# Tail of the up-projection re-ordered and the output stores split over the SP and ACT queues

A Trainium2 kernel in raw Bass, reviewed for correctness before it was run.

## The reference

~~~python
import numpy as np
import jax
import jax.numpy as jnp
def _softmax(x, axis=-1):
    return jax.nn.softmax(x, axis=axis)
def _gelu(x):
    return jax.nn.gelu(x, approximate=True)
def _silu(x):
    return jax.nn.silu(x)
def _sigmoid(x):
    return jax.nn.sigmoid(x)
def _layernorm(x, axis=-1, eps=1e-05):
    m = jnp.mean(x, axis=axis, keepdims=True)
    v = jnp.var(x, axis=axis, keepdims=True)
    return (x - m) / jnp.sqrt(v + eps)
def _scatter_add(tgt, idx, src, axis=0):
    return tgt.at[idx].add(src)
def _segment_sum(src, seg, n):
    return jax.ops.segment_sum(src, seg, n)
kernel_name = 'mk_cond_seq_d1_seqx_r2_d9a2a7'
def setup_inputs(seed: int=0):
    np.random.seed(seed)
    _w = jnp.asarray
    def _rec_inputs():
        import jax
        import jax.numpy as jnp
        _rk = jax.random.key(seed)
        x = -0.000125 + 0.9999 * jax.random.normal(jax.random.fold_in(_rk, 1), (4, 1024, 512), jnp.float32)
        _lenS = 1024 - jax.random.randint(jax.random.fold_in(_rk, 7), (4,), 0, max(1, 1024 // 4) + 1, jnp.int32)
        _lenS2 = 1024 - jax.random.randint(jax.random.fold_in(_rk, 8), (4,), 0, max(1, 1024 // 4) + 1, jnp.int32)
        cond_256 = 0.0061147 + 1.02565 * jax.random.normal(jax.random.fold_in(_rk, 11), (4, 128), jnp.float32)
        return (x, cond_256)
    x, cond_256 = _rec_inputs()
    def _L0_cond_setup():
        import jax, jax.numpy as jnp
        import numpy as np
        DIM = 512
        BN = 128
        H = 128
        DELTA_SCALE = 0.1
        key = jax.random.key(seed)
        ks = jax.random.split(key, 10)
        B, L = (16, 1024)
        def init(k, shape, fan_in):
            bound = 1.0 / np.sqrt(fan_in)
            return jax.random.uniform(k, shape, jnp.float32, -bound, bound)
        return {'x': jax.random.normal(ks[0], (B, L, DIM), jnp.float32), 'h_lang': jax.random.normal(ks[1], (B, H), jnp.float32), 'Wd': init(ks[2], (BN, DIM), DIM), 'bd': init(ks[3], (BN,), DIM), 'Wu': init(ks[4], (DIM, BN), BN), 'bu': init(ks[5], (DIM,), BN), 'Wdd': init(ks[6], (BN * DIM, H), H), 'bdd': init(ks[7], (BN * DIM,), H), 'Wdu': init(ks[8], (DIM * BN, H), H), 'bdu': init(ks[9], (DIM * BN,), H)}
    _L0_cond_all = _L0_cond_setup()
    _L0_cond_in = {k: v for k, v in _L0_cond_all.items() if k in ('Wd', 'bd', 'Wu', 'bu', 'Wdd', 'bdd', 'Wdu', 'bdu')}
    del _L0_cond_all
    return {'x': x, 'cond_256': cond_256, 'L0_cond_Wd': _L0_cond_in['Wd'], 'L0_cond_bd': _L0_cond_in['bd'], 'L0_cond_Wu': _L0_cond_in['Wu'], 'L0_cond_bu': _L0_cond_in['bu'], 'L0_cond_Wdd': _L0_cond_in['Wdd'], 'L0_cond_bdd': _L0_cond_in['bdd'], 'L0_cond_Wdu': _L0_cond_in['Wdu'], 'L0_cond_bdu': _L0_cond_in['bdu']}
def reference(x, cond_256, L0_cond_Wd, L0_cond_bd, L0_cond_Wu, L0_cond_bu, L0_cond_Wdd, L0_cond_bdd, L0_cond_Wdu, L0_cond_bdu):
    import jax
    import jax.numpy as jnp
    def _L0_cond_ref(x, h_lang, Wd, bd, Wu, bu, Wdd, bdd, Wdu, bdu):
        import jax, jax.numpy as jnp
        import numpy as np
        DIM = 512
        BN = 128
        H = 128
        DELTA_SCALE = 0.1
        B, L, D = x.shape
        dWd = ((h_lang @ Wdd.T + bdd) * DELTA_SCALE).reshape(B, BN, D)
        dWu = ((h_lang @ Wdu.T + bdu) * DELTA_SCALE).reshape(B, D, BN)
        Wd_b = Wd + dWd
        Wu_b = Wu + dWu
        down = jax.nn.relu(jnp.einsum('bld,bnd->bln', x, Wd_b) + bd)
        up = jnp.einsum('bln,bdn->bld', down, Wu_b) + bu
        return x + up
    x = _L0_cond_ref(x, cond_256, L0_cond_Wd, L0_cond_bd, L0_cond_Wu, L0_cond_bu, L0_cond_Wdd, L0_cond_bdd, L0_cond_Wdu, L0_cond_bdu)
    return x
_drawn_inputs = setup_inputs
def setup_inputs(seed=0):
    import zlib
    import numpy as np
    out = dict(_drawn_inputs(seed))
    spreads = {}
    factors = {'L0_cond_bd': 4.991}
    for name, (base, spread) in spreads.items():
        noise = np.random.default_rng([zlib.crc32(name.encode()), seed]).standard_normal(out[name].shape)
        drawn = base * np.exp(spread * noise) if base else spread * noise
        out[name] = jnp.asarray(drawn.astype(out[name].dtype))
    for name, factor in factors.items():
        out[name] = (out[name] * factor).astype(out[name].dtype)
    return out
~~~

## The kernel before

This version passed the check below.

~~~python
from contextlib import ExitStack
import concourse.bass as bass
from concourse import mybir
P = 128
QUAD = 32
B, L, D, N, H = 4, 1024, 512, 128, 128
DELTA_SCALE = 0.1
K = 16
CHUNK_ROWS = P * K
R = H // QUAD
Q = P // QUAD
COLS = K * QUAD
SLOTS = 4
CHUNKS = D * N // CHUNK_ROWS
GROUPS = CHUNKS // SLOTS
TURN_CHUNKS = 2 * SLOTS
TURNS = CHUNKS // TURN_CHUNKS
SQ = SLOTS * Q
PART = SQ * B
PAIR = 2
TILE = 32
FILL = PAIR * (TILE + Q * B)
FILL_STEP = TILE + Q * B
ORDER = (0, 2, 1, 3)
W_RING = 4
T_RING = 4
T_RING_U = 6
C = D // P
I = L // P
UNIT_I = 2
DOWN_UNITS = B * I // UNIT_I
BATCH_UNITS = I // UNIT_I
BANK_C = 2
BANK_RING = 4
X_PIECES = [(b, slice(i, i + 4)) for b in range(B) for i in range(0, I, 4)][:-1]
X_PIECES += [(B - 1, slice(i, i + UNIT_I)) for i in range(I - 4, I, UNIT_I)]
PIECE_OF = [j // 2 for j in range(DOWN_UNITS - 1)] + [len(X_PIECES) - 1]
XT_RING = 3
HALF = D // 2
QD = D // 4
EARLY = 2
UNITS = [(b, i, 4, q * QD, QD) for q in range(2) for b in range(EARLY) for i in range(0, I, 4)]
UNITS += [(b, i, 2, 0, HALF) for b in range(EARLY, B) for i in range(0, I, 2)][:-1]
UNITS += [(b, i, 4, 2 * QD, QD) for b in range(EARLY) for i in range(0, I, 4)]
UNITS += [(2, 0, 4, 2 * QD, QD), (2, 4, 2, 2 * QD, QD), (2, 6, 2, 2 * QD, QD), (3, 0, 4, 2 * QD, QD)]
UNITS += [(0, 0, 2, 3 * QD, QD), (0, 2, 2, 3 * QD, QD), (0, 4, 4, 3 * QD, QD)]
UNITS += [(b, i, 4, 3 * QD, QD) for b in range(1, B) for i in range(0, I, 4)][:-1]
UNITS += [(B - 1, I - 4, 2, HALF, HALF), (B - 1, I - 2, 2, 0, HALF), (B - 1, I - 2, 2, HALF, HALF)]
UP_UNITS = len(UNITS)
BANK_COLS = 2 * HALF
POOL_UNITS = 23
UP_RING = 3
TURN_AT = {0: 2, 1: 3, 2: 4, 3: 5, 4: 6, 5: 7, 8: 8, 9: 9, 10: 10, 11: 11, 12: 12, 13: 13, 17: 14}
DOWN_AT = {0: 1, 1: 2, 2: 3, 3: 4, 4: 5, 5: 6, 6: 7, 9: 8, 10: 9, 11: 10, 12: 11, 13: 12, 15: 13, 18: 14}
LAST_DOWN = DOWN_UNITS - 1
assert list(TURN_AT.values()) == list(range(2, LAST_DOWN))
assert list(DOWN_AT.values()) == list(range(1, LAST_DOWN))
UP_COUNT = {8: 1, 9: 1, 14: 2, 16: 1, 19: 2, 20: 2, 21: 1, 22: 2, 23: 1, 24: 2, 25: 1, 26: 1, 27: 2, 28: 2}
UP_AT, UP_BEFORE_LAST = {}, 0
for _t, _n in UP_COUNT.items():
    UP_AT[_t] = list(range(UP_BEFORE_LAST, UP_BEFORE_LAST + _n))
    UP_BEFORE_LAST += _n
UP_BEFORE_SUM = UP_BEFORE_LAST + 1
UP_BEFORE_DOWN = UP_BEFORE_SUM + 4
assert UP_BEFORE_SUM < POOL_UNITS <= UP_BEFORE_DOWN
BANK_USE = [("x", m) for m in range(4)]
for _t in range(CHUNKS):
    if _t in TURN_AT:
        BANK_USE += [("x", 2 * TURN_AT[_t]), ("x", 2 * TURN_AT[_t] + 1)]
    BANK_USE += [("up", e) for e in UP_AT.get(_t, ())]
BANK_USE += [("up", e) for e in range(UP_BEFORE_LAST, UP_BEFORE_SUM)]
BANK_USE += [("x", 2 * LAST_DOWN), ("x", 2 * LAST_DOWN + 1)]
BANK_USE += [("up", e) for e in range(UP_BEFORE_SUM, UP_UNITS)]
USE_OF = {use: k for k, use in enumerate(BANK_USE)}
X_LOAD_AT = {0: 0, 2: 1, 4: 2, 6: 3, 10: 4, 12: 5, 14: 6, 18: 7}
STORES = [(b, slice(0, I), slice(0, HALF)) for b in range(B - 1)] + [(B - 1, slice(0, I - 2), slice(0, HALF))]
STORES += [(0, slice(i, i + 2), slice(HALF, D)) for i in range(0, 4, 2)] + [(0, slice(4, I), slice(HALF, D))]
STORES += [(b, slice(i, i + 4), slice(HALF, D)) for b in range(1, B) for i in range(0, I, 4)][:-1]
STORES += [(B - 1, slice(I - 2, I), slice(0, HALF))]
STORES += [(B - 1, slice(i, i + 2), slice(HALF, D)) for i in range(I - 4, I, 2)]
LAST_PARTS = 2
def later(count, back):
    return not isinstance(count, int) or count >= back
def hyper_adapter(nc, x, cond, Wd, bd, Wu, bu, Wdd, bdd, Wdu, bdu, out):
    fp32 = mybir.dt.float32
    ALU = mybir.AluOpType
    ACT = mybir.ActivationFunctionType
    wdd_chunks = Wdd.rearrange("(c p k) h -> c p (k h)", p=P, k=K)
    wdu_chunks = Wdu.rearrange("(c p k) h -> c p (k h)", p=P, k=K)
    x_rows = x.rearrange("b (p i) d -> b p i d", p=P)
    out_rows = out.rearrange("b (p i) d -> b p i d", p=P)
    ctx = ExitStack()
    with ctx:
        def sb(name, shape, dt=fp32):
            return ctx.enter_context(nc.sbuf_tensor(name, shape, dt))
        def pb(name, shape, dt=fp32):
            return ctx.enter_context(nc.psum_tensor(name, shape, dt))
        def sem(name):
            return ctx.enter_context(nc.semaphore(name))
        xs = sb("xs", [P, B, I, D])
        w = sb("w", [P, W_RING, K * H])
        wt = sb("wt", [P, T_RING_U, R, COLS])
        g_rows = sb("g_rows", [P, 2, COLS])
        wd_b = sb("wd_b", [P, C, B, N])
        wu_b = sb("wu_b", [P, B, D])
        down = sb("down", [P, B, I, P])
        xt = sb("xt", [P, XT_RING, C, UNIT_I * P])
        up_s = sb("up_s", [P, UP_RING, 2 * HALF])
        base_d = sb("base_d", [P, D])
        fold = sb("fold", [P, PART])
        base_u = sb("base_u", [P, D])
        st = sb("st", [P, R, FILL])
        ident = sb("ident", [P, P])
        bu_all = sb("bu_all", [P, D])
        bd_col = sb("bd_col", [P, 1])
        h32 = sb("h32", [P, R, B])
        cond_rows = xt[0:B, 0, 0, 0:H].rearrange("b (r i) -> b r i", i=QUAD)
        cond_rep = xt[0:B, 0, 1:3, :].rearrange("b c (r q i) -> b (c r) q i", q=Q, i=QUAD)
        nat = [down[:, b, 0:C, :] for b in range(B)]
        bdd_nat = nat[1].rearrange("p c n -> p (c n)")
        wu_nat, bdu_nat = nat[2], nat[3]
        bu_row, ones = up_s[0:1, 0, 0:D], up_s[0:1, 1, 0:P]
        bd_row = up_s[0:1, 2, 0:N]
        gt_s = base_d[:].rearrange("p (c n) -> p c n", c=C)
        acc = [pb(f"acc{n}", [P, COLS]) for n in range(2)]
        gt = pb("gt", [P, C, P])
        dn = pb("dn", [P, UNIT_I * P])
        bank = [pb(f"bank{n}", [P, BANK_COLS]) for n in range(BANK_RING)]
        cond_loaded = sem("cond_loaded")
        bias_loaded = sem("bias_loaded")
        base_d_loaded = sem("base_d_loaded")
        base_u_loaded = sem("base_u_loaded")
        w_loaded = [sem(f"w_loaded{n}") for n in range(W_RING)]
        x_loaded = [sem(f"x_loaded{h}") for h in range(len(X_PIECES))]
        ident_zeroed = sem("ident_zeroed")
        ident_ready = sem("ident_ready")
        st_zeroed = sem("st_zeroed")
        cond_spread = sem("cond_spread")
        cond_turned = sem("cond_turned")
        h_copied = sem("h_copied")
        st_ready = sem("st_ready")
        base_d_summed = sem("base_d_summed")
        base_u_summed = sem("base_u_summed")
        fold_ready = sem("fold_ready")
        base_turned = sem("base_turned")
        base_ready = sem("base_ready")
        ones_ready = sem("ones_ready")
        bias_spread = sem("bias_spread")
        bu_ready = sem("bu_ready")
        bd_ready = sem("bd_ready")
        wt_ready = sem("wt_ready")
        pair_summed = sem("pair_summed")
        g_ready = sem("g_ready")
        g_turned = sem("g_turned")
        part1_added = sem("part1_added")
        last_added = sem("last_added")
        group_ready = sem("group_ready")
        gt_copied = sem("gt_copied")
        parts_added = sem("parts_added")
        group_added = sem("group_added")
        x_turned = sem("x_turned")
        x_copied = sem("x_copied")
        down_summed = sem("down_summed")
        down_ready = sem("down_ready")
        bu_added = sem("bu_added")
        up_summed = sem("up_summed")
        up_copied = sem("up_copied")
        pool_final = sem("pool_final")
        dve_final = sem("dve_final")
        out_stored = sem("out_stored")
        block = ctx.enter_context(nc.Block())
        def unit_at(e):
            b, i0, rows, c0, cols = UNITS[e]
            return b, slice(i0, i0 + rows), slice(c0, c0 + cols)
        def bank_of(kind, n):
            return bank[USE_OF[kind, n] % BANK_RING]
        def unit_x(e):
            b, rows, cols = unit_at(e)
            return xs[:, b, rows, cols]
        def unit_size(e):
            _, rows, cols = unit_at(e)
            return (rows.stop - rows.start) * (cols.stop - cols.start)
        def unit_sums(e, bank_or_copy):
            b, rows, cols = unit_at(e)
            return bank_or_copy[:, 0:unit_size(e)].rearrange("p (i d) -> p i d", d=cols.stop - cols.start)
        @block.sync
        def _(sp):
            def load_chunk(c, chunk, slot):
                if later(c, W_RING):
                    sp.wait_ge(wt_ready, c - W_RING + 1)
                sp.dma_start(w[:, slot, :], chunk).then_inc(w_loaded[slot], 16)
            def load_x(h):
                b, i = X_PIECES[h]
                sp.dma_start(xs[:, b, i], x_rows[b, :, i]).then_inc(x_loaded[h], 16)
            def turn(it):
                for u in range(TURN_CHUNKS):
                    c = TURN_CHUNKS * it + u
                    load_chunk(c, wdd_chunks[TURN_CHUNKS * it + u // SLOTS * SLOTS + ORDER[u % SLOTS]],
                               u % W_RING)
                    if u == 1 and isinstance(it, int):
                        load_base_d()
                    if u == 3 and isinstance(it, int):
                        load_base_u()
            def store(b, rows, cols):
                inside = [e for e in range(UP_UNITS) if unit_at(e)[0] == b
                          and rows.start <= unit_at(e)[1].start < rows.stop
                          and cols.start <= unit_at(e)[2].start < cols.stop]
                if min(inside) < POOL_UNITS:
                    sp.wait_ge(pool_final, max(e for e in inside if e < POOL_UNITS) + 1)
                if max(inside) >= POOL_UNITS:
                    sp.wait_ge(dve_final, max(inside) - POOL_UNITS + 1)
                sp.dma_start(out_rows[b, :, rows, cols], xs[:, b, rows, cols]).then_inc(out_stored, 16)
            def load_base_d():
                sp.dma_start(base_d[:], Wd).then_inc(base_d_loaded, 16)
                sp.dma_start(bdd_nat, bdd.rearrange("(n d) -> n d", d=D)).then_inc(base_d_loaded, 16)
            def load_base_u():
                sp.dma_start(wu_nat, Wu.rearrange("(d c) n -> d c n", c=C)).then_inc(base_u_loaded, 16)
                sp.dma_start(bdu_nat, bdu.rearrange("(d c n) -> d c n", c=C, n=N)).then_inc(base_u_loaded, 16)
            turn(0)
            with sp.Fori(1, TURNS) as it:
                turn(it)
            for t in range(CHUNKS):
                if t in X_LOAD_AT:
                    load_x(X_LOAD_AT[t])
                load_chunk(CHUNKS + t, wdu_chunks[t // SLOTS * SLOTS + ORDER[t % SLOTS]], t % W_RING)
            load_x(len(X_PIECES) - 1)
            stores = 0
            for b, rows, cols in STORES:
                store(b, rows, cols)
                stores += 1
            sp.wait_ge(out_stored, 16 * stores)
        @block.vector
        def _(dve):
            dve.wait_ge(cond_loaded, 16)
            nc.vector.tensor_copy(cond_rep, cond_rows.unsqueeze(2).to_broadcast([B, R, Q, QUAD])
                                  ).then_inc(cond_spread, 1)
            dve.wait_ge(cond_turned, 1)
            nc.vector.tensor_copy(h32[:], gt[:, 0, 0:R * B].rearrange("p (r b) -> p r b", b=B)
                                  ).then_inc(h_copied, 1)
            dve.wait_ge(h_copied, 1)
            dve.wait_ge(st_zeroed, 1)
            for q in range(Q):
                rows = slice(QUAD * q, QUAD * (q + 1))
                place = st[rows].rearrange("p r (s z) -> p r s z", z=FILL_STEP)[:, :, :, q * B:(q + 1) * B]
                nc.vector.tensor_copy(place, h32[rows].unsqueeze(2).to_broadcast([QUAD, R, PAIR, B])
                                      ).then_inc(st_ready, 1)
            def transpose(slot, tslot, loaded, summed):
                dve.wait_ge(w_loaded[slot], loaded)
                if summed is not None:
                    dve.wait_ge(pair_summed, summed)
                nc.vector.transpose(wt[:, tslot].rearrange("p r (k j) -> p k r j", j=QUAD),
                                    w[:, slot, :].rearrange("p (k r h) -> p k r h", r=R, h=QUAD)
                                    ).then_inc(wt_ready, 1)
            def add_last_group():
                g, d = 2 * GROUPS - 1, slice(D - D // GROUPS, D)
                total = wu_b[:, :, d].rearrange("p b (s c) -> p c s b", c=C)
                base = base_u[:, d].rearrange("p (s c) -> p c s", c=C)
                parts = gt[:].rearrange("p c (a s b) -> p c a s b", s=SQ, b=B)
                dve.wait_ge(g_turned, g + 1)
                nc.vector.tensor_tensor(total, parts[:, :, 1], base.unsqueeze(3).to_broadcast([P, C, SQ, B]),
                                        ALU.add).then_inc(part1_added, 1)
                dve.wait_ge(part1_added, 1)
                nc.vector.tensor_tensor(total, parts[:, :, 0], total, ALU.add).then_inc(last_added, 1)
            def turn(it):
                for u in range(TURN_CHUNKS):
                    c = TURN_CHUNKS * it + u
                    transpose(u % W_RING, u % T_RING, 16 * (2 * it + u // W_RING + 1),
                              SLOTS * it + u // PAIR - 1 if later(c, T_RING) else None)
                    if u == 3 and isinstance(it, int):
                        dve.wait_ge(ident_ready, 1)
                        nc.vector.tensor_tensor(fold[:], ident[:, 0:PART], ident[:, PART:P], ALU.add
                                                ).then_inc(fold_ready, 1)
                        dve.wait_ge(base_d_loaded, 16 * 2)
                        nc.vector.scalar_tensor_tensor(base_d[:], bdd_nat, DELTA_SCALE, base_d[:],
                                                       ALU.mult, ALU.add).then_inc(base_d_summed, 1)
                    if u == 5 and isinstance(it, int):
                        dve.wait_ge(base_u_loaded, 16 * 2)
                        nc.vector.scalar_tensor_tensor(wu_nat, bdu_nat, DELTA_SCALE, wu_nat,
                                                       ALU.mult, ALU.add).then_inc(base_u_summed, 1)
            turn(0)
            with dve.Fori(1, TURNS) as it:
                turn(it)
            def finish_unit(e):
                b, rows, _ = unit_at(e)
                dve.wait_ge(bu_added, (b * I + rows.stop) // UNIT_I)
                dve.wait_ge(up_summed, e + 1)
                nc.vector.tensor_tensor(unit_x(e), unit_sums(e, bank_of("up", e)[:]), unit_x(e), ALU.add
                                        ).then_inc(dve_final, 1)
            dve.wait_ge(base_ready, 1)
            for t in range(CHUNKS - 1):
                c, pair = CHUNKS + t, t // PAIR
                ring = T_RING_U // PAIR
                summed = CHUNKS // PAIR + (pair - ring + 1 if pair >= ring else pair - 1)
                transpose(t % W_RING, t % T_RING_U, 16 * (c // W_RING + 1),
                          summed if pair < T_RING // PAIR or pair >= ring else None)
            tslot = (CHUNKS - 1) % T_RING_U
            dve.wait_ge(w_loaded[W_RING - 1], 16 * (2 * CHUNKS // W_RING))
            for a in range(LAST_PARTS):
                k = slice(a * K // LAST_PARTS, (a + 1) * K // LAST_PARTS)
                dve.wait_ge(pair_summed, (2 * CHUNKS - T_RING_U) // PAIR)
                nc.vector.transpose(wt[:, tslot].rearrange("p r (k j) -> p k r j", j=QUAD)[:, k],
                                    w[:, W_RING - 1].rearrange("p (k r h) -> p k r h", r=R, h=QUAD)[:, k]
                                    ).then_inc(wt_ready, 1)
            add_last_group()
            for e in range(POOL_UNITS, UP_UNITS):
                finish_unit(e)
        @block.scalar
        def _(act):
            act.dma_start(cond_rows, cond.rearrange("b (r i) -> b r i", i=QUAD)).then_inc(cond_loaded, 16)
            act.dma_start(bu_row, bu.rearrange("(o d) -> o d", o=1)).then_inc(bias_loaded, 16)
            act.dma_start(bd_row, bd.rearrange("(o n) -> o n", o=1)).then_inc(bias_loaded, 16)
            def copy_group(g, n):
                act.wait_ge(pair_summed, PAIR * (g + 1))
                if later(g, 2):
                    act.wait_ge(g_turned, g - 1)
                nc.scalar.activation(g_rows[:, n].rearrange("p (j k) -> p j k", k=K),
                                     acc[n][:].rearrange("p (k j) -> p j k", k=K),
                                     ACT.Copy, scale=DELTA_SCALE).then_inc(g_ready, 1)
            def store_group(g):
                act.wait_ge(g_turned, g + 1)
                nc.scalar.activation(wd_b[:, :, :, bass.ds(g * SQ, SQ)].rearrange("p c b s -> p c s b"),
                                     gt[:, :, 0:PART].rearrange("p c (s b) -> p c s b", b=B), ACT.Copy
                                     ).then_inc(group_ready, 1)
            def turn(it):
                for n in range(2):
                    if n == 1 or not isinstance(it, int):
                        copy_group(2 * it + n - 1, 1 - n)
                        store_group(2 * it + n - 1)
                    if n == 1 and isinstance(it, int):
                        act.wait_ge(base_turned, 1)
                        nc.scalar.activation(base_u[:].rearrange("n (d c) -> n c d", c=C),
                                             bank[1][:].rearrange("n (c d) -> n c d", c=C), ACT.Copy
                                             ).then_inc(base_ready, 1)
                        act.wait_ge(bias_spread, 1)
                        nc.scalar.activation(bu_all[:], bank[2][:, 0:D], ACT.Copy).then_inc(bu_ready, 1)
                        nc.scalar.activation(bd_col[:], bank[3][:, 0:1], ACT.Copy).then_inc(bd_ready, 1)
            turn(0)
            with act.Fori(1, TURNS) as it:
                turn(it)
            def copy_turned(g):
                act.wait_ge(g_turned, g + 1)
                if g > GROUPS:
                    act.wait_ge(group_added, g - GROUPS)
                nc.scalar.activation(gt_s, gt[:], ACT.Copy).then_inc(gt_copied, 1)
            def copy_x(m):
                j, c0 = m // 2, m % 2 * BANK_C
                act.wait_ge(x_turned, m + 1)
                if j >= XT_RING:
                    act.wait_ge(down_summed, j - XT_RING + 1)
                nc.scalar.activation(xt[:, j % XT_RING, c0:c0 + BANK_C, :],
                                     bank_of("x", m)[:].rearrange("p (c l) -> p c l", c=BANK_C),
                                     ACT.Copy).then_inc(x_copied, 1)
            def copy_down(j):
                act.wait_ge(down_summed, j + 1)
                b, i0 = j // BATCH_UNITS, j % BATCH_UNITS * UNIT_I
                nc.scalar.activation(down[:, b, i0:i0 + UNIT_I, :],
                                     dn[:].rearrange("p (i l) -> p i l", i=UNIT_I),
                                     ACT.Relu, bias=bd_col[:]).then_inc(down_ready, 1)
            def copy_up(e):
                act.wait_ge(up_summed, e + 1)
                if e >= UP_RING:
                    act.wait_ge(pool_final, e - UP_RING + 1)
                size = unit_size(e)
                nc.scalar.activation(up_s[:, e % UP_RING, 0:size], bank_of("up", e)[:, 0:size], ACT.Copy
                                     ).then_inc(up_copied, 1)
            def copy_x_unit(j):
                copy_x(2 * j)
                copy_x(2 * j + 1)
            copy_group(GROUPS - 1, (GROUPS - 1) % 2)
            copy_x_unit(0)
            store_group(GROUPS - 1)
            copy_x_unit(1)
            act.wait_ge(bd_ready, 1)
            copy_down(0)
            for t in range(CHUNKS - PAIR):
                if t % SLOTS == 2:
                    g = (CHUNKS + t) // SLOTS
                    copy_group(g, g % 2)
                if t % SLOTS == SLOTS - 1:
                    copy_turned((CHUNKS + t) // SLOTS)
                if t in TURN_AT:
                    copy_x_unit(TURN_AT[t])
                if t in DOWN_AT:
                    copy_down(DOWN_AT[t])
                for e in UP_AT.get(t, ()):
                    copy_up(e)
            for e in range(UP_BEFORE_LAST, UP_BEFORE_SUM):
                copy_up(e)
            copy_group(2 * GROUPS - 1, 1)
            copy_x_unit(LAST_DOWN)
            for e in range(UP_BEFORE_SUM, POOL_UNITS):
                copy_up(e)
            copy_down(LAST_DOWN)
        @block.gpsimd
        def _(pool):
            nc.gpsimd.memset(ident[:], 0.0).then_inc(ident_zeroed, 1)
            pool.wait_ge(ident_zeroed, 1)
            nc.gpsimd.affine_select(out=ident[:], in_=ident[:], compare_op=ALU.not_equal, fill=1.0,
                                    base=0, pattern=[[-1, P]], channel_multiplier=1
                                    ).then_inc(ident_ready, 1)
            nc.gpsimd.memset(st[:], 0.0).then_inc(st_zeroed, 1)
            nc.gpsimd.memset(ones, 1.0).then_inc(ones_ready, 1)
            pool.wait_ge(bu_ready, 1)
            bu_pair = bu_all[:].unsqueeze(1).to_broadcast([P, UNIT_I, D])
            def add_bu(j):
                b, i0 = j // BATCH_UNITS, j % BATCH_UNITS * UNIT_I
                pool.wait_ge(x_turned, 2 * (j + 1))
                nc.gpsimd.tensor_tensor(xs[:, b, i0:i0 + UNIT_I], xs[:, b, i0:i0 + UNIT_I], bu_pair, ALU.add
                                        ).then_inc(bu_added, 1)
            def finish_unit(e):
                b, rows, _ = unit_at(e)
                pool.wait_ge(bu_added, (b * I + rows.stop) // UNIT_I)
                pool.wait_ge(up_copied, e + 1)
                nc.gpsimd.tensor_tensor(unit_x(e), unit_sums(e, up_s[:, e % UP_RING]), unit_x(e), ALU.add
                                        ).then_inc(pool_final, 1)
            def add_group(n):
                d = slice(n * D // GROUPS, (n + 1) * D // GROUPS)
                total = wu_b[:, :, d].rearrange("p b (s c) -> p c s b", c=C)
                base = base_u[:, d].rearrange("p (s c) -> p c s", c=C)
                parts = gt_s.rearrange("p c (a s b) -> p c a s b", s=SQ, b=B)
                pool.wait_ge(gt_copied, n + 1)
                nc.gpsimd.tensor_tensor(parts[:, :, 0], parts[:, :, 0], parts[:, :, 1], ALU.add
                                        ).then_inc(parts_added, 1)
                pool.wait_ge(parts_added, n + 1)
                nc.gpsimd.tensor_tensor(total, parts[:, :, 0], base.unsqueeze(3).to_broadcast([P, C, SQ, B]),
                                        ALU.add).then_inc(group_added, 1)
            add_bu(0)
            add_bu(1)
            for t in range(CHUNKS - PAIR):
                if t in TURN_AT:
                    add_bu(TURN_AT[t])
                if t % SLOTS == SLOTS - 1:
                    add_group(t // SLOTS)
                for e in UP_AT.get(t, ()):
                    finish_unit(e)
            for e in range(UP_BEFORE_LAST, UP_BEFORE_SUM):
                finish_unit(e)
            add_bu(LAST_DOWN)
            for e in range(UP_BEFORE_SUM, POOL_UNITS):
                finish_unit(e)
        @block.tensor
        def _(pe):
            pe.wait_ge(cond_spread, 1)
            pe.wait_ge(ident_ready, 1)
            for r in range(R):
                last = nc.tensor.transpose(gt[:, 0, r * B:(r + 1) * B],
                                           cond_rep[:, r].rearrange("b q i -> b (q i)"), ident[0:B, 0:B])
            last.then_inc(cond_turned, 1)
            def sum_pair(c, low, slot, a):
                pe.wait_ge(wt_ready, c + PAIR)
                for r in range(R):
                    for h in range(PAIR):
                        place = 2 * (r % 2) + h
                        last = nc.tensor.matmul(a[TILE * place:TILE * (place + 1)],
                                                st[:, r, low * TILE:(low + 1) * TILE], wt[:, slot + h, r],
                                                start=low == 0 and r < 2, stop=low == 1 and r >= 2)
                last.then_inc(pair_summed, 1)
            def turn_down_group(g, n):
                pe.wait_ge(g_ready, g + 1)
                if later(g, 1):
                    pe.wait_ge(group_ready, g)
                for k in range(C):
                    nc.tensor.matmul(gt[:, k, 0:PART], g_rows[:, n, k * P:(k + 1) * P], fold[:],
                                     start=True, stop=False)
                    pick = ident[:, bass.ds(g * SQ, SQ)].unsqueeze(2).to_broadcast([P, SQ, B])
                    last = nc.tensor.matmul(gt[:, k, 0:PART], base_d[:, k * P:(k + 1) * P], pick,
                                            start=False, stop=True)
                last.then_inc(g_turned, 1)
            def turn_up_group(g):
                pe.wait_ge(g_ready, g + 1)
                if g == GROUPS:
                    pe.wait_ge(group_ready, GROUPS)
                else:
                    pe.wait_ge(gt_copied, g - GROUPS)
                for k in range(C):
                    last = nc.tensor.transpose(gt[:, k], g_rows[:, g % 2, k * P:(k + 1) * P], ident[:])
                last.then_inc(g_turned, 1)
            pe.wait_ge(st_ready, Q)
            def turn(it):
                for u in range(TURN_CHUNKS):
                    c, s, n = TURN_CHUNKS * it + u, u % SLOTS, u // SLOTS
                    if s == 0 and later(it, 1):
                        pe.wait_ge(g_ready, 2 * it + n - 1)
                    if s % PAIR == 0:
                        sum_pair(c, s // PAIR, u % T_RING, acc[n][:])
                    if u == 6 and isinstance(it, int):
                        pe.wait_ge(base_u_summed, 1)
                        for k in range(C):
                            last = nc.tensor.transpose(bank[1][:, k * P:(k + 1) * P], wu_nat[:, k], ident[:])
                        last.then_inc(base_turned, 1)
                        pe.wait_ge(bias_loaded, 16 * 2)
                        pe.wait_ge(ones_ready, 1)
                        nc.tensor.matmul(bank[2][:, 0:D], ones, bu_row, start=True, stop=True)
                        nc.tensor.matmul(bank[3][:, 0:1], bd_row, ones[:, 0:1], start=True, stop=True
                                         ).then_inc(bias_spread, 1)
                    if u == 1 and not isinstance(it, int):
                        turn_down_group(2 * it - 1, 1)
                    if u == SLOTS + 1:
                        if isinstance(it, int):
                            pe.wait_ge(fold_ready, 1)
                            pe.wait_ge(base_d_summed, 1)
                        turn_down_group(2 * it, 0)
            turn(0)
            with pe.Fori(1, TURNS) as it:
                turn(it)
            def wait_bank(kind, n):
                use = USE_OF[kind, n] - BANK_RING
                if use < 0:
                    pe.wait_ge(base_ready, 1)
                    pe.wait_ge(bu_ready, 1)
                    pe.wait_ge(bd_ready, 1)
                    return
                kind, n = BANK_USE[use]
                if kind == "x":
                    pe.wait_ge(x_copied, n + 1)
                elif n < POOL_UNITS:
                    pe.wait_ge(up_copied, n + 1)
                else:
                    pe.wait_ge(dve_final, n - POOL_UNITS + 1)
            def turn_x(m):
                j, c0 = m // 2, m % 2 * BANK_C
                b, i0 = j // BATCH_UNITS, j % BATCH_UNITS * UNIT_I
                pe.wait_ge(x_loaded[PIECE_OF[j]], 16)
                wait_bank("x", m)
                for n, (c, i) in enumerate((c, i) for c in range(c0, c0 + BANK_C) for i in range(UNIT_I)):
                    last = nc.tensor.transpose(bank_of("x", m)[:, n * P:(n + 1) * P],
                                               xs[:, b, i0 + i, c * P:(c + 1) * P], ident[:])
                last.then_inc(x_turned, 1)
            def down_unit(j):
                pe.wait_ge(x_copied, 2 * (j + 1))
                if j == 0:
                    pe.wait_ge(group_ready, GROUPS)
                if j >= 1:
                    pe.wait_ge(down_ready, j)
                for c in range(C):
                    last = nc.tensor.matmul(dn[:], wd_b[:, c, j // BATCH_UNITS], xt[:, j % XT_RING, c],
                                            start=c == 0, stop=c == C - 1)
                last.then_inc(down_summed, 1)
            def turn_x_unit(j):
                turn_x(2 * j)
                turn_x(2 * j + 1)
            def downs_for(e):
                b, rows, _ = unit_at(e)
                return (b * I + rows.stop) // UNIT_I
            def up_unit(e):
                b, rows, cols = unit_at(e)
                if e == 0 or cols.stop > unit_at(e - 1)[2].stop:
                    pe.wait_ge(group_added, min(cols.stop * GROUPS // D, GROUPS - 1))
                    if cols.stop == D:
                        pe.wait_ge(last_added, 1)
                if downs_for(e) > max([downs_for(before) for before in range(e)], default=0):
                    pe.wait_ge(down_ready, downs_for(e))
                wait_bank("up", e)
                place = unit_sums(e, bank_of("up", e)[:])
                for n, i in enumerate(range(rows.start, rows.stop)):
                    last = nc.tensor.matmul(place[:, n], down[:, b, i], wu_b[:, b, cols], start=True, stop=True)
                last.then_inc(up_summed, 1)
            def sum_last_pair(part, ready, a):
                pe.wait_ge(wt_ready, ready)
                low = 1
                for r in range(R):
                    for h in range(PAIR):
                        place = 2 * (r % 2) + h
                        last = nc.tensor.matmul(a[TILE * place:TILE * (place + 1), part],
                                                st[:, r, low * TILE:(low + 1) * TILE],
                                                wt[:, (CHUNKS - PAIR + h) % T_RING_U, r, part],
                                                start=False, stop=r >= 2 and part.stop == COLS)
                return last
            turn_x_unit(0)
            turn_down_group(GROUPS - 1, (GROUPS - 1) % 2)
            turn_x_unit(1)
            down_unit(0)
            for t in range(CHUNKS - PAIR):
                c, s, g = CHUNKS + t, t % SLOTS, (CHUNKS + t) // SLOTS
                if s == 0:
                    pe.wait_ge(g_ready, g - 1)
                if s % PAIR == 0:
                    sum_pair(c, s // PAIR, t % T_RING_U, acc[g % 2][:])
                if s == SLOTS - 1:
                    turn_up_group(g)
                if t in TURN_AT:
                    turn_x_unit(TURN_AT[t])
                if t in DOWN_AT:
                    down_unit(DOWN_AT[t])
                for e in UP_AT.get(t, ()):
                    up_unit(e)
            for e in range(UP_BEFORE_LAST, UP_BEFORE_SUM):
                up_unit(e)
            for a in range(LAST_PARTS):
                part = slice(a * COLS // LAST_PARTS, (a + 1) * COLS // LAST_PARTS)
                last = sum_last_pair(part, 2 * CHUNKS + a, acc[1][:])
            last.then_inc(pair_summed, 1)
            turn_x_unit(LAST_DOWN)
            turn_up_group(2 * GROUPS - 1)
            for e in range(UP_BEFORE_SUM, UP_BEFORE_DOWN):
                up_unit(e)
            down_unit(LAST_DOWN)
            for e in range(UP_BEFORE_DOWN, UP_UNITS):
                up_unit(e)
_INS = ['x', 'cond_256', 'L0_cond_Wd', 'L0_cond_bd', 'L0_cond_Wu', 'L0_cond_bu',
        'L0_cond_Wdd', 'L0_cond_bdd', 'L0_cond_Wdu', 'L0_cond_bdu']
_OUTS = [((B, L, D), 'float32')]
def kernel(**inputs):
    import numpy as _np
    import concourse.bacc as _bacc
    from concourse import mybir as _mybir
    from concourse.bass_utils import run_bass_kernel_spmd as _run
    nc = _bacc.Bacc("TRN2", target_bir_lowering=False, num_devices=1)
    arrays, args = {}, []
    for name in _INS:
        a = _np.ascontiguousarray(inputs[name])
        arrays[f"in_{name}_dram"] = a
        args.append(nc.dram_tensor(f"in_{name}_dram", a.shape, _mybir.dt.from_np(a.dtype), kind="ExternalInput").ap())
    for i, (shape, dtype) in enumerate(_OUTS):
        dt = _mybir.dt.from_np(_np.dtype(dtype))
        args.append(nc.dram_tensor(f"out_{i}_dram", shape, dt, kind="ExternalOutput").ap())
    hyper_adapter(nc, *args)
    r = _run(nc, [arrays], core_ids=[0])
    return r.results[0]["out_0_dram"]
~~~

## The change

The change shortens the end of the kernel. The unit list is re-cut so that the first half of batch 3's upper columns comes last, as two 256-column units. One unit fewer goes through the ScalarE/GpSimd path, and more up units run on TensorE ahead of the last down unit. The output stores are regrouped and every second late one is issued from the ACT queue, so two sequencers share the issue work at the end. The wait for finished weight columns is now made only when a unit reaches past every earlier unit's columns.

~~~diff
--- before.py
+++ after.py
@@ -41,44 +41,45 @@
 EARLY = 2
 UNITS = [(b, i, 4, q * QD, QD) for q in range(2) for b in range(EARLY) for i in range(0, I, 4)]
 UNITS += [(b, i, 2, 0, HALF) for b in range(EARLY, B) for i in range(0, I, 2)][:-1]
 UNITS += [(b, i, 4, 2 * QD, QD) for b in range(EARLY) for i in range(0, I, 4)]
-UNITS += [(2, 0, 4, 2 * QD, QD), (2, 4, 2, 2 * QD, QD), (2, 6, 2, 2 * QD, QD), (3, 0, 4, 2 * QD, QD)]
+UNITS += [(2, 0, 4, 2 * QD, QD), (2, 4, 2, 2 * QD, QD), (2, 6, 2, 2 * QD, QD)]
 UNITS += [(0, 0, 2, 3 * QD, QD), (0, 2, 2, 3 * QD, QD), (0, 4, 4, 3 * QD, QD)]
-UNITS += [(b, i, 4, 3 * QD, QD) for b in range(1, B) for i in range(0, I, 4)][:-1]
+UNITS += [(b, i, 4, 3 * QD, QD) for b in range(1, B - 1) for i in range(0, I, 4)]
 UNITS += [(B - 1, I - 4, 2, HALF, HALF), (B - 1, I - 2, 2, 0, HALF), (B - 1, I - 2, 2, HALF, HALF)]
+UNITS += [(B - 1, i, 2, HALF, HALF) for i in range(0, I - 4, 2)]
 UP_UNITS = len(UNITS)
 BANK_COLS = 2 * HALF
-POOL_UNITS = 23
+POOL_UNITS = 22
 UP_RING = 3
 TURN_AT = {0: 2, 1: 3, 2: 4, 3: 5, 4: 6, 5: 7, 8: 8, 9: 9, 10: 10, 11: 11, 12: 12, 13: 13, 17: 14}
 DOWN_AT = {0: 1, 1: 2, 2: 3, 3: 4, 4: 5, 5: 6, 6: 7, 9: 8, 10: 9, 11: 10, 12: 11, 13: 12, 15: 13, 18: 14}
 LAST_DOWN = DOWN_UNITS - 1
 assert list(TURN_AT.values()) == list(range(2, LAST_DOWN))
 assert list(DOWN_AT.values()) == list(range(1, LAST_DOWN))
-UP_COUNT = {8: 1, 9: 1, 14: 2, 16: 1, 19: 2, 20: 2, 21: 1, 22: 2, 23: 1, 24: 2, 25: 1, 26: 1, 27: 2, 28: 2}
+UP_COUNT = {8: 1, 9: 1, 14: 2, 16: 1, 19: 2, 20: 2, 21: 1, 22: 2, 23: 1, 24: 2, 25: 1, 26: 1, 27: 2, 28: 1}
 UP_AT, UP_BEFORE_LAST = {}, 0
 for _t, _n in UP_COUNT.items():
     UP_AT[_t] = list(range(UP_BEFORE_LAST, UP_BEFORE_LAST + _n))
     UP_BEFORE_LAST += _n
-UP_BEFORE_SUM = UP_BEFORE_LAST + 1
-UP_BEFORE_DOWN = UP_BEFORE_SUM + 4
+UP_BEFORE_SUM = UP_BEFORE_LAST
+UP_BEFORE_DOWN = UP_BEFORE_SUM + 7
 assert UP_BEFORE_SUM < POOL_UNITS <= UP_BEFORE_DOWN
 BANK_USE = [("x", m) for m in range(4)]
 for _t in range(CHUNKS):
     if _t in TURN_AT:
         BANK_USE += [("x", 2 * TURN_AT[_t]), ("x", 2 * TURN_AT[_t] + 1)]
     BANK_USE += [("up", e) for e in UP_AT.get(_t, ())]
-BANK_USE += [("up", e) for e in range(UP_BEFORE_LAST, UP_BEFORE_SUM)]
 BANK_USE += [("x", 2 * LAST_DOWN), ("x", 2 * LAST_DOWN + 1)]
 BANK_USE += [("up", e) for e in range(UP_BEFORE_SUM, UP_UNITS)]
 USE_OF = {use: k for k, use in enumerate(BANK_USE)}
 X_LOAD_AT = {0: 0, 2: 1, 4: 2, 6: 3, 10: 4, 12: 5, 14: 6, 18: 7}
-STORES = [(b, slice(0, I), slice(0, HALF)) for b in range(B - 1)] + [(B - 1, slice(0, I - 2), slice(0, HALF))]
+STORES = [(b, slice(0, I), slice(0, HALF)) for b in range(B - 1)] + [(B - 1, slice(0, 4), slice(0, HALF))]
 STORES += [(0, slice(i, i + 2), slice(HALF, D)) for i in range(0, 4, 2)] + [(0, slice(4, I), slice(HALF, D))]
-STORES += [(b, slice(i, i + 4), slice(HALF, D)) for b in range(1, B) for i in range(0, I, 4)][:-1]
-STORES += [(B - 1, slice(I - 2, I), slice(0, HALF))]
-STORES += [(B - 1, slice(i, i + 2), slice(HALF, D)) for i in range(I - 4, I, 2)]
+STORES += [(b, slice(i, i + 4), slice(HALF, D)) for b in range(1, B - 1) for i in range(0, I, 4)]
+STORES += [(B - 1, slice(4, I), slice(0, D))]
+STORES += [(B - 1, slice(i, i + 2), slice(HALF, D)) for i in range(0, 4, 2)]
+ACT_STORES = range(B + 1, len(STORES), 2)
 LAST_PARTS = 2
 def later(count, back):
     return not isinstance(count, int) or count >= back
 def hyper_adapter(nc, x, cond, Wd, bd, Wu, bu, Wdd, bdd, Wdu, bdu, out):
@@ -168,8 +169,17 @@
         pool_final = sem("pool_final")
         dve_final = sem("dve_final")
         out_stored = sem("out_stored")
         block = ctx.enter_context(nc.Block())
+        def store(queue, b, rows, cols):
+            inside = [e for e in range(UP_UNITS) if unit_at(e)[0] == b
+                      and rows.start <= unit_at(e)[1].start < rows.stop
+                      and cols.start <= unit_at(e)[2].start < cols.stop]
+            if min(inside) < POOL_UNITS:
+                queue.wait_ge(pool_final, max(e for e in inside if e < POOL_UNITS) + 1)
+            if max(inside) >= POOL_UNITS:
+                queue.wait_ge(dve_final, max(inside) - POOL_UNITS + 1)
+            queue.dma_start(out_rows[b, :, rows, cols], xs[:, b, rows, cols]).then_inc(out_stored, 16)
         def unit_at(e):
             b, i0, rows, c0, cols = UNITS[e]
             return b, slice(i0, i0 + rows), slice(c0, c0 + cols)
         def bank_of(kind, n):
@@ -200,17 +210,8 @@
                     if u == 1 and isinstance(it, int):
                         load_base_d()
                     if u == 3 and isinstance(it, int):
                         load_base_u()
-            def store(b, rows, cols):
-                inside = [e for e in range(UP_UNITS) if unit_at(e)[0] == b
-                          and rows.start <= unit_at(e)[1].start < rows.stop
-                          and cols.start <= unit_at(e)[2].start < cols.stop]
-                if min(inside) < POOL_UNITS:
-                    sp.wait_ge(pool_final, max(e for e in inside if e < POOL_UNITS) + 1)
-                if max(inside) >= POOL_UNITS:
-                    sp.wait_ge(dve_final, max(inside) - POOL_UNITS + 1)
-                sp.dma_start(out_rows[b, :, rows, cols], xs[:, b, rows, cols]).then_inc(out_stored, 16)
             def load_base_d():
                 sp.dma_start(base_d[:], Wd).then_inc(base_d_loaded, 16)
                 sp.dma_start(bdd_nat, bdd.rearrange("(n d) -> n d", d=D)).then_inc(base_d_loaded, 16)
             def load_base_u():
@@ -223,13 +224,12 @@
                 if t in X_LOAD_AT:
                     load_x(X_LOAD_AT[t])
                 load_chunk(CHUNKS + t, wdu_chunks[t // SLOTS * SLOTS + ORDER[t % SLOTS]], t % W_RING)
             load_x(len(X_PIECES) - 1)
-            stores = 0
-            for b, rows, cols in STORES:
-                store(b, rows, cols)
-                stores += 1
-            sp.wait_ge(out_stored, 16 * stores)
+            for n, (b, rows, cols) in enumerate(STORES):
+                if n not in ACT_STORES:
+                    store(sp, b, rows, cols)
+            sp.wait_ge(out_stored, 16 * len(STORES))
         @block.vector
         def _(dve):
             dve.wait_ge(cond_loaded, 16)
             nc.vector.tensor_copy(cond_rep, cond_rows.unsqueeze(2).to_broadcast([B, R, Q, QUAD])
@@ -383,15 +383,15 @@
                 if t in DOWN_AT:
                     copy_down(DOWN_AT[t])
                 for e in UP_AT.get(t, ()):
                     copy_up(e)
-            for e in range(UP_BEFORE_LAST, UP_BEFORE_SUM):
-                copy_up(e)
             copy_group(2 * GROUPS - 1, 1)
             copy_x_unit(LAST_DOWN)
             for e in range(UP_BEFORE_SUM, POOL_UNITS):
                 copy_up(e)
             copy_down(LAST_DOWN)
+            for n in ACT_STORES:
+                store(act, *STORES[n])
         @block.gpsimd
         def _(pool):
             nc.gpsimd.memset(ident[:], 0.0).then_inc(ident_zeroed, 1)
             pool.wait_ge(ident_zeroed, 1)
@@ -432,10 +432,8 @@
                 if t % SLOTS == SLOTS - 1:
                     add_group(t // SLOTS)
                 for e in UP_AT.get(t, ()):
                     finish_unit(e)
-            for e in range(UP_BEFORE_LAST, UP_BEFORE_SUM):
-                finish_unit(e)
             add_bu(LAST_DOWN)
             for e in range(UP_BEFORE_SUM, POOL_UNITS):
                 finish_unit(e)
         @block.tensor
@@ -543,9 +541,9 @@
                 b, rows, _ = unit_at(e)
                 return (b * I + rows.stop) // UNIT_I
             def up_unit(e):
                 b, rows, cols = unit_at(e)
-                if e == 0 or cols.stop > unit_at(e - 1)[2].stop:
+                if cols.stop > max([unit_at(before)[2].stop for before in range(e)], default=0):
                     pe.wait_ge(group_added, min(cols.stop * GROUPS // D, GROUPS - 1))
                     if cols.stop == D:
                         pe.wait_ge(last_added, 1)
                 if downs_for(e) > max([downs_for(before) for before in range(e)], default=0):
@@ -583,10 +581,8 @@
                 if t in DOWN_AT:
                     down_unit(DOWN_AT[t])
                 for e in UP_AT.get(t, ()):
                     up_unit(e)
-            for e in range(UP_BEFORE_LAST, UP_BEFORE_SUM):
-                up_unit(e)
             for a in range(LAST_PARTS):
                 part = slice(a * COLS // LAST_PARTS, (a + 1) * COLS // LAST_PARTS)
                 last = sum_last_pair(part, 2 * CHUNKS + a, acc[1][:])
             last.then_inc(pair_summed, 1)
~~~

## The check

The check is the build for the chip, then a run in the instruction-level simulator with its race detector on. The run must end, and the outputs must be finite and agree with the reference within bounds. The ways it can end:

A. it passes
B. a data race: two accesses to the same memory (SBUF, PSUM or DRAM) that nothing orders, a PSUM bank conflict among them
C. a semaphore race: a wait that different increments can meet, or an increment or clear that is not ordered with a wait and can change what the wait sees
D. deadlock or hang: instructions wait on each other for ever, whether the build finds the cycle, the simulator stops, or the run times out
E. NaN or inf turns up in an output or on the way
F. wrong values: finite, but they differ from the reference by more than the check allows
G. a read of memory that was never written or still holds another tile's data, or an access out of bounds
H. the build refuses the kernel: no space, an operand or instruction that the hardware rules do not allow, or a check of the builder such as low-precision accumulation
I. the chip stops the program with an error

## The review, before the run

**Unit list.** The new `UNITS` has 34 entries.
- e0–e7 are batches 0 and 1, columns 0:256.
- e8–e14 are batches 2 and 3, columns 0:256, without rows 6:8 of batch 3.
- e15–e21 are columns 256:384 of batches 0 to 2.
- e22–e28 are columns 384:512 of batches 0 to 2.
- e29–e31 are batch 3: (4:6, upper), (6:8, lower), (6:8, upper).
- e32 and e33 are batch 3 rows 0:2 and 2:4, upper.

Every element of `xs` is covered once. `UP_COUNT` sums to 20, so `UP_BEFORE_SUM` is 20 and `UP_BEFORE_DOWN` is 27, and the assert 20 < 22 <= 27 holds. ScalarE copies e0–e21, GpSimd finishes e0–e21 and VectorE finishes e22–e33, all in ascending order, so the counts are exact.

**PSUM banks.** `BANK_USE` must match TensorE's order. The main loop ends with up19 at use 49, x30 and x31 are 50 and 51, and up20–up33 are 52–65. TensorE issues `turn_x_unit(LAST_DOWN)` and then e20 onward, which agrees.
- x30 and x31 wait for `up_copied` 17 and 18.
- up20 and up21 wait for `up_copied` 19 and 20.
- up22 and up23 wait for `x_copied` 31 and 32.
- up24 and up25 wait for `up_copied` 21 and 22.
- up26 to up33 wait for `dve_final` 1 to 8.

Each bank's reader has finished before TensorE writes it again.

**Deadlock.** ScalarE's tail is `copy_group(15)`, x30/x31, up20, up21, `copy_down(15)`, then stores. `copy_down(15)` needs the down unit that follows up26, and up26 needs only `dve_final` 1. VectorE reaches e22 after `add_last_group`, which needs `g_turned` 16; TensorE issues that before up20. e30 is the first unit that needs `down_ready` 16, and it follows `down_unit(LAST_DOWN)`. No cycle appears.

**Column waits.** `cols.stop > max(...)` fires at e0, e4, e15 and e22. These wait for `group_added` 2, 4, 6 and 7, and e22 also waits for `last_added`. The later narrow-then-wide step e30 to e31 needs no new wait, because TensorE already passed the one at e22.

**Stores.** There are 14, disjoint, covering the whole output. ACT issues 5, 7, 9, 11 and 13. Sampled waits:
- Store 10 waits for `pool_final` 22 and `dve_final` 7.
- Store 11 (batch 3, rows 4:8, all columns) waits for 15 and 10.
- Stores 12 and 13 wait for `dve_final` 11 and 12.

**Least trusted place: store 5,** `(0, 2:4, 256:512)`, now on ACT. `inside` selects by a unit's start row, so it finds only e23. It misses e15, which starts at row 0 but writes rows 2:4 of columns 256:384. Before, store 4 on SP had already waited for `pool_final` 16 on the same queue. Now the only explicit wait is `dve_final` 2.

The order still follows from a chain:
- `copy_up(19)` waits for `pool_final` 17, so e15 is finished.
- `copy_x(31)` follows it on ScalarE and raises `x_copied` to 32.
- up23 waits for that through `wait_bank`.
- VectorE's e23 waits for `up_summed` 24 and then raises `dve_final` to 2.

The chain does not depend on ACT's sequencer waiting for its own earlier activations. `copy_up(21)` also waits for `pool_final` 19 ahead of the stores.

**`out_stored`.** Two queues now increment it. The only wait is `16 * len(STORES)` = 224, the full total, so every store is needed to meet it. The Trainium skill ("DMA: Bandwidth & Descriptors") says completions are not FIFO and a partial count proves nothing; no partial count is used here.

**Other items.**
- `up_s` reuse: `pool_final >= e - 2` still holds for e20 and e21.
- `xs` residual: VectorE waits for `bu_added` up to 16, which `add_bu(LAST_DOWN)` supplies.
- `down` for e32 and e33 was written by units 12 and 13, ordered by earlier `down_ready` waits on TensorE.
- Shapes: each unit is at most 512 fp32, one bank.
- `store` refers to `unit_at`, which is defined before any block body runs.
- Numerics: the same products and sums as before, so no new NaN or rounding risk.

Chances: A 0.90, B 0.05, C 0.02, D 0.01, E 0.002, F 0.01, G 0.003, H 0.004, I 0.001.

Forecast: A

## The result

The version passed the check. It also gave the right result on a Trainium2 chip.

## Which parts matter

Each of these was run through the same check:

- the change without its part at lines 45 to 58 (from `UNITS += [(2, 0, 4, 2 * QD, QD), (2, 4, 2, 2 * QD, QD), (2, 6, 2, 2 * `) of the kernel before: was refused by the build ("ValueError: min() iterable argument is empty /   line 612, in kernel: hyper_adapter(nc, *args) /   line 306, in hyper_adapter: @block.scalar")
- the change without its part at lines 204 to 231 (from `def store(b, rows, cols):`) of the kernel before: failed with a data race ("RaceCondition: Single-core race (core 0) / WRITE(out_0_dram) without proper synchronization with prior op WRITE(out_0_dram) that updates out_stored to 96, but this WRITE only waited on out_stored >= 0. Both are SDMA packets (numbered per (queue, engine) ring, over the whole run, in the order their producers registered them): prior is packets on HWDGE queue of SP (qSPDynamicHW) engines 0,1,2,3,4,5,6,7,8,9,10,11,12,13,14,15 (#82 on engine 0); current is packets on HWDGE queue of Activation (qActDynamicHW) engines 0,1,2,3,4,5,6,7,8,9,10,11,12,13,14,15 (#3 o")

## Why

The version passed the check and gave the right result on a chip. No failed earlier try is shown. Two left-out runs show which parts depend on each other.

**Units and stores must be cut together.** `store` picks a store's units by their start row: `rows.start <= unit_at(e)[1].start < rows.stop`. The new `UNITS` splits batch 3's upper columns at rows 0:2 and 2:4 (e32, e33), as `STORES` does. With lines 45 to 58 left out, the old four-row units of batch 3 start only at row 0. The store `(B - 1, slice(2, 4), slice(HALF, D))` then finds no unit, and the build stops with "ValueError: min() iterable argument is empty", in `@block.scalar`. That store is index 13, and `ACT_STORES = range(B + 1, len(STORES), 2)` is 5, 7, 9, 11, 13, so ACT is where it shows.

**Each store has one owner.** SP now runs `if n not in ACT_STORES`, and ACT runs the rest. With lines 204 to 231 left out, SP stores all 14 and ACT repeats five. The detector reports two writes of `out_0_dram`, with "updates out_stored to 96" for the earlier one. SP's sixth store, index 5, raises the count to 6 × 16 = 96, and ACT's first store is also index 5.

**Store 5** (batch 0, rows 2:4, upper columns) is the least guarded. Its filter finds e23 alone, so its explicit wait is `dve_final` 2. Unit e15 starts at row 0 and also writes rows 2:4 of columns 256:384. In the old version, store 4 had already waited on the same queue for `pool_final` 16. On ACT, `copy_up(18)` has `act.wait_ge(pool_final, e - UP_RING + 1)`, which is 16, and `copy_up(21)` waits for 19. Both stand before the stores in ACT's stream, so e15 is finished. The cover comes from the ring of three copies, not from `store`. On a queue that never waited for `pool_final`, store 5 would lean on longer chains through TensorE and `dve_final` 2, such as up20's wait for `up_copied` 19 or up23's for `x_copied` 32 (not run).

**Banks.** `wait_bank` takes each bank's previous use from `BANK_USE` and relies on that list following TensorE's order. The loop ends with up19 at use 49, x30 and x31 are 50 and 51, and up20 to up33 are 52 to 65. TensorE runs `turn_x_unit(LAST_DOWN)` and then e20, as listed. The deleted loops over `UP_BEFORE_LAST` to `UP_BEFORE_SUM` would now be empty, so dropping them changes no order.

**No cycle.** e30 is the first unit that needs `down_ready` 16. TensorE issues up20 to up26, then `down_unit(LAST_DOWN)`, then e27 onward. Had `UP_BEFORE_DOWN` been 31 or more, e30 would stand before `down_unit(LAST_DOWN)` and wait for a `down_ready` that follows it: a hang (not run).

**Column wait.** `max([unit_at(before)[2].stop ...])` fires at e0, e4, e15 and e22. The old test against `e - 1` would fire once more at e31, on values already reached, so this edit only drops two redundant waits, on `group_added` and `last_added` (not run).

**Final wait.** `sp.wait_ge(out_stored, 16 * len(STORES))` is 224, the sum of all 14 stores over both queues, so no subset can meet it.

The evidence does not show whether the change is faster. No run removes the wait that covers store 5.

## On a chip

The chip run gave the right result, so little is left open for these inputs; one good run does not cover every timing in which the SP and ACT stores may finish. The Trainium skill, "DMA: Bandwidth & Descriptors", says completion is not FIFO per issuing engine. The code meets that with one wait for the full count of 224.

## The review in hindsight

The forecast was right. The deciding step was store 5: the review saw that `inside` selects by start row, that e15 is therefore missed, and that the old cover came from SP's earlier wait in store 4. It then looked for what orders e15 on the new queue instead of stopping at the missing wait.

Its main chain runs through `copy_x(31)`, `wait_bank` of up23 and VectorE's e23. That chain is sound but long. The shorter proof is ACT's own `pool_final` waits inside `copy_up`, ahead of the stores on the same queue; the review gives this only in its last sentence on store 5.

The store waits were sampled, not all written out. The counts given agree with the code, and the ones left out (for example store 3 with `pool_final` 14 and store 9 with 20 and 6) check out too.

## What to carry to other kernels

When stores or other consumers move to a second queue, list the waits that the first queue had already passed and find what replaces each one, since an earlier command's wait may have covered a later command. Where waits are computed from a work list by start index, check units that begin outside the range and reach into it; here an empty filter stopped the build, while store 5's filter, which misses e15 but finds e23, built without complaint. When work is split between two issuers, check that every item has exactly one owner: the run without the split on the first issuer gave a write-write race on the output.
